# A change to a kernel

A Trainium2 kernel in Tile. Each change is traced through the code before it is run; then its result is given, and at the end why.

## The inputs

The reference program's inputs, by name, type and shape:

~~~text
L0_attn_x: float32 [16, 256, 128]
L0_attn_Wqkv: float32 [384, 128]
L0_attn_Wo: float32 [128, 128]
L0_attn_log_xi: float32 [16]
L0_attn_pi_gate_logit: float32 [16]
L0_attn_e_gate_logit: float32 [16]
L0_ffn_wg: float32 [128, 8]
L0_ffn_w_gate: float32 [8, 128, 512]
L0_ffn_w_down: float32 [8, 512, 128]
L1_attn_Wq: float32 [128, 128]
L1_attn_bq: float32 [128]
L1_attn_Wk: float32 [128, 128]
L1_attn_bk: float32 [128]
L1_attn_Wv: float32 [128, 128]
L1_attn_bv: float32 [128]
L1_attn_q_scale: float32 [8]
L1_attn_q_bias: float32 [8]
L1_attn_k_scale: float32 [8]
L1_attn_k_bias: float32 [8]
L1_attn_v_scale: float32 [8]
L1_attn_v_bias: float32 [8]
L1_attn_Wo: float32 [128, 128]
L1_attn_bo: float32 [128]
L1_ffn_W1: float32 [8, 128, 512]
L1_ffn_b1: float32 [8, 512]
L1_ffn_W2: float32 [8, 256, 128]
L1_ffn_b2: float32 [8, 128]
L1_ffn_Wr: float32 [128, 8]
L1_ffn_br: float32 [8]
~~~

## The kernel

This version passes the check below. Parts that the changes do not touch are left out, as marked.

~~~python
from contextlib import ExitStack
import math
import numpy as np
import concourse.bass as bass
import concourse.tile as tile
from concourse import mybir
from concourse._compat import with_exitstack
F32 = mybir.dt.float32
F32R = mybir.dt.float32r
BF = mybir.dt.bfloat16
I32 = mybir.dt.int32
AF = mybir.ActivationFunctionType
ALU = mybir.AluOpType
AX = mybir.AxisListType
PSUM = bass.MemoryType.PSUM
DRAM = bass.MemoryType.DRAM
T = 4096
NT = 32
D = 128
E = 8
CAP = 1024
NB = 16
S = 256
NT0 = 64
NT1 = 71
SQ8 = math.sqrt(8.0)
TWO_PI = 2.0 * math.pi
# ... lines 28 to 30 left out
RND = 12582912.0
GT = 8
LA = 14
FR = 84
TP = 3
@with_exitstack
def tile_macaron(ctx: ExitStack, tc: tile.TileContext, A, out, phases=("m0", "a0", "m0", "m1", "a1", "m1")):
    nc = tc.nc
    V, G, SC, PE, SY = nc.vector, nc.gpsimd, nc.scalar, nc.tensor, nc.sync
    cp = ctx.enter_context(tc.tile_pool(name="cp", bufs=1))
    dp = ctx.enter_context(tc.tile_pool(name="dp", bufs=1, space=DRAM))
    lp = ctx.enter_context(tc.tile_pool(name="lp", bufs=2))
    def const(name, shape, dt=F32):
        return cp.tile(shape, dt, tag=name, name=name)
    def load(name, shape=None, dt=F32):
        ap = A[name]
        t = const(name, list(shape or ap.shape), dt)
        SY.dma_start(t, ap)
        return t
    X = const("X", [128, NT, D])
    for g in range(4):
        SY.dma_start(X[:, 8 * g : 8 * g + 8, :], A["x"][g * 1024 : (g + 1) * 1024, :].rearrange("(t p) d -> p t d", p=128))
    ident = load("ident")
# ... lines 54 to 71 left out
    oneb = const("oneb", [128, 128], BF)
    G.memset(oneb, 1.0)
    XN = dp.tile([T, D], F32, tag="XN", name="XN")
    def pool(st, name, bufs, space=None, side=None):
        kw = {} if space is None else {"space": space}
        if side:
            kw["side"] = side
        return st.enter_context(tc.tile_pool(name=name, bufs=bufs, reuse_waits="tile", **kw))
    def ln_stats(pl, t0, n, shift, act):
        mv = pl.tile([128, n, 2], F32, tag="ln_mv", name="ln_mv")
        for i in range(n):
            st = pl.tile([128, 6], F32, tag="ln_st", name="ln_st")
            V.bn_stats(st, X[:, t0 + i, :])
            V.bn_aggr(mv[:, i, :], st)
        h = pl.tile([128, n], F32, tag="ln_h", name="ln_h")
        V.tensor_scalar(h, mv[:, :, 1], -0.5, -0.5e-5, ALU.mult, ALU.add)
        y = pl.tile([128, n], F32, tag="ln_r", name="ln_r")
# ... lines 89 to 91 left out
        else:
            ti = pl.tile([128, n], I32, tag="ln_i", name="ln_i")
            v = pl.tile([128, n], F32, tag="ln_v", name="ln_v")
# ... lines 95 to 97 left out
        a = pl.tile([128, n], F32, tag="ln_a", name="ln_a")
        for _ in range(1 if act else 3):
# ... lines 100 to 102 left out
        b = pl.tile([128, n], F32, tag="ln_b", name="ln_b")
        V.scalar_tensor_tensor(b, mv[:, :, 0], -1.0, y, ALU.mult, ALU.mult)
        if shift:
            V.tensor_scalar(b, b, shift, None, ALU.add)
        return y, b
    def ln_steps(pl, t0, n, shift):
        mv = pl.tile([128, n, 2], F32, tag="ln_mv", name="ln_mv")
        st = pl.tile([128, n, 6], F32, tag="ln_st", name="ln_st")
# ... lines 111 to 116 left out
        y = pl.tile([128, n], F32, tag="ln_r", name="ln_r")
        SC.activation(y, mv[:, :, 1], AF.Ln, bias=eps5)
        h = pl.tile([128, n], F32, tag="ln_h", name="ln_h")
        V.tensor_scalar(h, mv[:, :, 1], -0.5, -0.5e-5, ALU.mult, ALU.add)
        yield 1
        SC.activation(y, y, AF.Exp, scale=-0.5)
        yield 1
        a = pl.tile([128, n], F32, tag="ln_a", name="ln_a")
# ... lines 125 to 130 left out
        b = pl.tile([128, n], F32, tag="ln_b", name="ln_b")
        V.scalar_tensor_tensor(b, mv[:, :, 0], -1.0, y, ALU.mult, ALU.mult)
        yield 1
        if shift:
            V.tensor_scalar(b, b, shift, None, ALU.add)
            yield 1
        return y, b
    def drain(g):
        while True:
            try:
                next(g)
            except StopIteration as e:
                return e.value
    class Routing:
        def __init__(self, layer):
            self.layer = layer
            self.W = W0 if layer == 0 else W1
            self.nt = NT0 if layer == 0 else NT1
            self.LG = const("LG", [128, NT, E])
            self.MK = const("MK", [128, 2, NT, E], BF)
# ... lines 151 to 156 left out
            self.fidx = const("fidx", [128, 2, NT], I32)
            self.gidx = const("gidx", [128, NT1], I32)
            self.sidx = const("sidx", [128, NT1], I32)
            self.PI = const("PI", [128, 2, 2, NT0])
            self.eid = const("eid", [1, NT1], I32) if layer == 1 else None
        def r1(self, t0, n, pp, wk, act):
            sh = 1.0 / D if self.layer == 1 else 0.0
            r, b = (yield from ln_steps(wk, t0, n, sh)) if act else ln_stats(lp, t0, n, sh, act)
            xn = wk.tile([128, n, D], F32, tag="rxn", name="rxn")
            for i in range(n):
# ... lines 167 to 169 left out
            tp = pp.tile([128, n * 128], F32, tag="mx", name="rtp")
            for i in range(n):
                PE.transpose(tp[:, i * 128 : (i + 1) * 128], xn[:, i, :], ident)
            yield 1
            xT = wk.tile([128, n * 128], F32, tag="rxT", name="rxT")
            SC.activation(xT, tp, AF.Copy)
            yield TP
            pl = pp.tile([128, n, E], F32, tag="mx", name="rpl")
            for i in range(n):
                PE.matmul(pl[:, i, :], lhsT=xT[:, i * 128 : (i + 1) * 128], rhs=self.W["wr"], start=True, stop=True)
            yield 1
            SC.activation(self.LG[:, t0 : t0 + n, :], pl, AF.Copy)
            yield 1
        def r2(self, g, pp, wk):
            t = slice(g * GT, (g + 1) * GT)
            lg, MK, WW, MM = self.LG[:, t, :], self.MK[:, :, t, :], self.WW[:, :, t], self.MM[:, :, t]
            def be(a):
                return a.rearrange("p (t o) -> p t o", o=1).to_broadcast([128, GT, E])
            dsc = desc.rearrange("p (o e) -> p o e", o=1).to_broadcast([128, GT, E])
            eq = wk.tile([128, GT, E], F32, tag="eq", name="eq")
# ... lines 190 to 203 left out
            lc = pp.tile([128, 2, GT, E], F32, tag="mx", name="rlc")
            PE.matmul(lc, lhsT=trib, rhs=MK, start=True, stop=False)
            old, new = self.CS[g % 2], self.CS[1 - g % 2]
            if g:
                PE.matmul(lc, lhsT=oneb, rhs=old.rearrange("p c (o e) -> p c o e", o=1).to_broadcast([128, 2, GT, E]), start=False, stop=False)
            for i in range(GT - 1):
                PE.matmul(lc[:, :, i + 1 :, :], lhsT=oneb, rhs=MK[:, :, i : i + 1, :].to_broadcast([128, 2, GT - 1 - i, E]),
                          start=False, stop=i == GT - 2)
            ct = wk.tile([128, 2, E], F32, tag="ct", name="ct")
            yield 1
# ... lines 214 to 220 left out
            lm = wk.tile([128, 2, GT, E], F32, tag="lm", name="lm")
# ... lines 222 to 225 left out
            if self.layer == 0:
# ... lines 227 to 230 left out
                V.tensor_tensor(sl[:, 0], sl[:, 0], self.LO[:, 0, t], ALU.add)
                V.tensor_tensor(sl[:, 1], sl[:, 1], self.LO[:, 1, t], ALU.subtract)
                ov = wk.tile([128, 2, GT], F32, tag="ov", name="ov")
                V.tensor_scalar(ov, self.LO[:, :, t], float(CAP), 65536.0, ALU.is_ge, ALU.mult)
# ... lines 235 to 239 left out
        def slots(self, sl, c, t0, pp, wk):
            nt = self.nt
            k = wk.tile([128, GT], F32, tag="sk", name="sk")
            kb = wk.tile([128, GT], BF, tag="skb", name="skb")
            wb = wk.tile([128, GT], BF, tag="swb", name="swb")
# ... lines 245 to 251 left out
            def be(a, n):
                return a.rearrange("p (o t) -> p o t", o=1).to_broadcast([128, n, GT])
            oh = wk.tile([128, 128, GT], BF, tag="oh", name="oh")
            V.tensor_tensor(oh, iotx, be(wb, 128), ALU.is_equal)
            yield 1
            kv = wk.tile([128, 3, nt, GT], BF, tag="kv", name="kv")
            V.tensor_tensor(kv[:, 2], iotx[:, :nt, :], be(kb, nt), ALU.is_equal)
            yield 1
            V.tensor_tensor(kv[:, 0], kv[:, 2], be((tval0 if self.layer == 0 else tval1)[:, c, t0 : t0 + GT], nt), ALU.mult)
            SC.activation(kv[:, 1], kv[:, 2], AF.Copy, scale=pidx)
            yield 1
            ps = pp.tile([128, 2, nt], F32, tag="mx", name="rpi")
            for i in range(GT):
                PE.matmul(ps, lhsT=oh[:, :, i], rhs=kv[:, 0:2, :, i], start=i == 0, stop=i == GT - 1)
            if self.layer == 0:
                acc = self.PI[:, c]
                first = t0 == 0
            else:
                acc = self.PI.rearrange("p a b n -> p (a b n)")[:, : 2 * nt].rearrange("p (a n) -> p a n", a=2)
                first = t0 == 0 and c == 0
            yield 1
            if first:
                V.tensor_copy(acc, ps)
            else:
                V.tensor_tensor(acc, acc, ps, ALU.add)
            yield 1
            return acc
        def fin1(self, pp, wk):
            nt = self.nt
            tt = pp.tile([128, 2, E], F32, tag="mx", name="rtt")
            PE.matmul(tt, lhsT=oneb, rhs=self.cs, start=True, stop=True)
            def f32(tag, shape, pl=lp):
                return pl.tile(shape, F32, tag="f" + tag, name=tag, bufs=1)
            if self.layer == 0:
# ... lines 286 to 290 left out
                pa = f32("pa", [128, 2, nt])
                V.tensor_tensor(pa, self.PI[:, 0], self.PI[:, 1], ALU.subtract)
                V.tensor_tensor(pa, pa, sel.rearrange("p (o n) -> p o n", o=1).to_broadcast([128, 2, nt]), ALU.mult)
                V.tensor_tensor(pa, pa, self.PI[:, 1], ALU.add)
# ... lines 295 to 299 left out
            else:
# ... lines 301 to 313 left out
                bs = f32("bs", [128, 2, E])
                V.tensor_tensor(bs[:, 0], cu, te, ALU.subtract)
                V.tensor_scalar(bs[:, 0], bs[:, 0], 128.0, None, ALU.mult)
                V.tensor_tensor(bs[:, 1], bs[:, 0], n1, ALU.add)
# ... lines 318 to 331 left out
                V.tensor_copy(self.gidx[:, :nt], tk)
                cmp = f32("cmp", [1, NT1, E], wk)
                V.tensor_tensor(cmp, cu[0:1, :].rearrange("p (o e) -> p o e", o=1).to_broadcast([1, NT1, E]),
                                iot[0:1, :NT1].rearrange("p (t o) -> p t o", o=1).to_broadcast([1, NT1, E]), ALU.is_le)
                ef = f32("ef", [1, NT1])
                V.tensor_reduce(ef, cmp, AX.X, ALU.add)
                V.tensor_scalar(ef, ef, float(E - 1), None, ALU.min)
                V.tensor_copy(self.eid, ef)
                self.left = (pi, tk)
        def fin2(self):
            nt = self.nt
            def f32(tag, shape):
                return lp.tile(shape, F32, tag="f" + tag, name=tag, bufs=1)
            if self.layer == 0:
                n1, sel, pa, tk = self.left
                em = f32("em", [128, nt])
                V.tensor_scalar(em, pa[:, 0], 0.0, 65536.0, ALU.is_equal, ALU.mult)
                V.tensor_tensor(tk, tk, em, ALU.add)
                V.scalar_tensor_tensor(tk, sel, -float(T), tk, ALU.mult, ALU.add)
                V.tensor_scalar(tk, tk, float(T), None, ALU.add)
                V.tensor_copy(self.sidx[:, :nt], tk)
                t2 = f32("t2", [128, NT, E])
                V.tensor_tensor(t2, self.MK[:, 1], n1.rearrange("p (o e) -> p o e", o=1).to_broadcast([128, NT, E]), ALU.mult)
                u = f32("u", [128, 2, NT])
                V.tensor_reduce(u[:, 1], t2, AX.X, ALU.add)
                V.tensor_copy(u[:, 0], self.LO[:, 0])
                V.tensor_tensor(u[:, 1], u[:, 1], self.LO[:, 1], ALU.add)
                kp = f32("kp", [128, 2, NT])
                V.tensor_scalar(kp, u, float(CAP), None, ALU.is_lt)
                self.gates()
                V.tensor_tensor(self.gk, self.gk, kp, ALU.mult)
                V.tensor_scalar(u, self.SL, 0.0, float(E * CAP - 1), ALU.max, ALU.min)
                V.tensor_copy(self.fidx, u)
            else:
                pi, tk = self.left
                em = f32("em", [128, nt])
                V.tensor_scalar(em, pi[:, 0], 0.0, 65536.0, ALU.is_equal, ALU.mult)
                V.tensor_tensor(tk, tk, em, ALU.add)
                V.tensor_scalar(em, pi[:, 0], 0.0, float(T), ALU.is_lt, ALU.mult)
                V.tensor_tensor(tk, tk, em, ALU.add)
                V.tensor_copy(self.sidx[:, :nt], tk)
                self.gates()
                V.tensor_copy(self.fidx, self.SL)
        def gates(self):
            dd = lp.tile([128, NT], F32, tag="dd", name="dd", bufs=1)
            V.tensor_tensor(dd, self.MM[:, 1], self.MM[:, 0], ALU.subtract)
            SC.activation(dd, dd, AF.Tanh, scale=0.5)
            V.tensor_scalar(self.gk[:, 0], dd, -0.25, 0.25, ALU.mult, ALU.add)
            V.tensor_scalar(self.gk[:, 1], dd, 0.25, 0.25, ALU.mult, ALU.add)
        def alone(self, comb):
            with ExitStack() as st:
                pp = pool(st, "rps", 6, PSUM)
                wk = pool(st, "rwk", 2)
                for g in range(NT // GT):
                    for s in range(GT // 4):
                        t0 = g * GT + 4 * s
                        for i in range(4):
                            comb(t0 + i, wk)
                        drain(self.r1(t0, 4, pp, wk, False))
                    drain(self.r2(g, pp, wk))
                self.fin1(pp, wk)
        def last(self):
            with ExitStack() as st:
                pp = pool(st, "fps", 4, PSUM)
                wk = pool(st, "fwk", 2)
                self.fin1(pp, wk)
    def experts(R, scatter, prep=None):
        layer, W = R.layer, R.W
        dst = W["Y"] if scatter else W["EO"]
        key = f"rows{len(groups)}"
        groups.append(key)
        rows = []
        with ExitStack() as st:
            ps = pool(st, "eps", 1, PSUM)
            wk = pool(st, "ewk", 2)
            def emit_rows(eo, j0, n):
                if not scatter:
                    SY.dma_start(dst[j0 * 128 : (j0 + n) * 128, :].rearrange("(t p) d -> p t d", p=128), eo[:, :n, :])
                    return
                for i in range(n):
                    ins = G.indirect_dma_start(out=dst, out_offset=bass.IndirectOffsetOnAxis(ap=R.sidx[:, j0 + i : j0 + i + 1], axis=0),
                                               in_=eo[:, i, :], in_offset=None, bounds_check=2 * T - 1, oob_is_err=False).ins
                    if rows:
                        tc.declare_no_dep(ins, group=key, reason="the rows of two slots are never the same")
                    tc.add_to_no_dep_group(key, ins)
                    rows.append(ins)
            def gather(gx, j0, n):
                for i in range(n):
                    G.indirect_dma_start(out=gx[:, i, :], out_offset=None, in_=XN,
                                         in_offset=bass.IndirectOffsetOnAxis(ap=R.gidx[:, j0 + i : j0 + i + 1], axis=0))
            first = True
            if layer == 0:
                for q in range(NT0 // 4):
                    e = q // 2
                    gx = wk.tile([128, 4, D], F32, tag="gx", name="gx", bufs=3)
                    gather(gx, 4 * q, 4)
                    tp = ps.tile([128, 512], F32, tag="tp", name="tp", bufs=2)
                    for i in range(4):
                        PE.transpose(tp[:, i * 128 : (i + 1) * 128], gx[:, i, :], ident)
                    xh = wk.tile([128, 512], F32R, tag="xh", name="xh")
                    SC.activation(xh, tp, AF.Copy)
                    xl = wk.tile([128, 512], F32R, tag="xl", name="xl")
                    V.tensor_tensor(xl, tp, xh.bitcast(F32), ALU.subtract)
                    hs = []
                    for f in range(4):
                        ph = ps.tile([128, 512], F32, tag="ph", name="ph", bufs=3)
                        wh = W["gh"][:, e, f * 128 : (f + 1) * 128]
                        wl = W["gl"][:, e, f * 128 : (f + 1) * 128]
                        PE.matmul(ph, lhsT=wh, rhs=xh, start=True, stop=False)
                        PE.matmul(ph, lhsT=wl, rhs=xh, start=False, stop=False)
                        PE.matmul(ph, lhsT=wh, rhs=xl, start=False, stop=True)
                        ge = wk.tile([128, 512], F32, tag="ge", name="ge")
                        SC.activation(ge, ph, AF.Gelu)
                        hh = wk.tile([128, 512], F32R, tag="hh", name="hh", bufs=5)
                        V.tensor_copy(hh, ge)
                        hl = wk.tile([128, 512], F32R, tag="hl", name="hl", bufs=5)
                        V.tensor_tensor(hl, ge, hh.bitcast(F32), ALU.subtract)
                        hs.append((hh, hl))
                    if first:
                        R.fin2()
                        first = False
                    if prep is not None and q % 2 == 1:
                        prep(q // 2, ps, wk)
                    po = ps.tile([128, 512], F32, tag="po", name="po")
                    for f in range(4):
                        hh, hl = hs[f]
                        PE.matmul(po, lhsT=W["dh"][:, e, f, :], rhs=hh, start=f == 0, stop=False)
                        PE.matmul(po, lhsT=W["dl"][:, e, f, :], rhs=hh, start=False, stop=False)
                        PE.matmul(po, lhsT=W["dh"][:, e, f, :], rhs=hl, start=False, stop=f == 3)
                    oT = wk.tile([128, 512], F32, tag="oT", name="oT")
                    SC.activation(oT, po, AF.Copy)
                    tq = ps.tile([128, 4, D], F32, tag="tq", name="tq", bufs=2)
                    for i in range(4):
                        PE.transpose(tq[:, i, :], oT[:, i * 128 : (i + 1) * 128], ident)
                    eo = wk.tile([128, 4, D], F32, tag="eo", name="eo")
                    SC.activation(eo, tq, AF.Copy)
                    emit_rows(eo, 4 * q, 4)
            else:
                lastmm = []
                for j0 in range(0, NT1, 2):
                    n = min(2, NT1 - j0)
                    gx = wk.tile([128, 2, D], F32, tag="gx", name="gx", bufs=4)
                    gather(gx, j0, n)
                    tp = ps.tile([128, 256], F32, tag="tp", name="tp", bufs=2)
                    for i in range(n):
                        PE.transpose(tp[:, i * 128 : (i + 1) * 128], gx[:, i, :], ident)
                    xh = wk.tile([128, 256], F32R, tag="xh", name="xh")
                    SC.activation(xh[:, : n * 128], tp[:, : n * 128], AF.Copy)
                    xl = wk.tile([128, 256], F32R, tag="xl", name="xl")
                    V.tensor_tensor(xl[:, : n * 128], tp[:, : n * 128], xh.bitcast(F32)[:, : n * 128], ALU.subtract)
                    eo = wk.tile([128, 2, D], F32, tag="eo", name="eo", bufs=3)
                    for i in range(n):
                        j = j0 + i
                        if len(lastmm) >= 3:
                            with tc.issue_after(lastmm[-3]):
                                r = PE.value_load(R.eid[0:1, j : j + 1], min_val=0, max_val=E - 1)
                        else:
                            r = PE.value_load(R.eid[0:1, j : j + 1], min_val=0, max_val=E - 1)
                        ph = ps.tile([128, 512], F32, tag="ph", name="ph", bufs=3)
                        xs = slice(i * 128, (i + 1) * 128)
                        PE.matmul(ph, lhsT=xh[:, xs], rhs=W["w1h"][:, bass.ds(r, 1), :], start=True, stop=False)
                        PE.matmul(ph, lhsT=xh[:, xs], rhs=W["w1l"][:, bass.ds(r, 1), :], start=False, stop=False)
                        PE.matmul(ph, lhsT=xl[:, xs], rhs=W["w1h"][:, bass.ds(r, 1), :], start=False, stop=True)
                        sa = wk.tile([128, 256], F32, tag="sa", name="sa")
                        SC.activation(sa, ph[:, 0:256], AF.Silu)
                        ac = wk.tile([128, 256], F32, tag="ac", name="ac")
                        V.tensor_tensor(ac, ph[:, 256:512], sa, ALU.mult)
                        ta = ps.tile([128, 256], F32, tag="ta", name="ta")
                        for f in range(2):
                            PE.transpose(ta[:, f * 128 : (f + 1) * 128], ac[:, f * 128 : (f + 1) * 128], ident)
                        aT = wk.tile([128, 256], F32, tag="aT", name="aT")
                        SC.activation(aT, ta, AF.Copy)
                        po = ps.tile([128, D], F32, tag="po", name="po", bufs=2)
                        for f in range(2):
                            PE.matmul(po, lhsT=aT[:, f * 128 : (f + 1) * 128], rhs=W["w2"][:, bass.ds(r, 1), f, :], start=f == 0, stop=False)
                        lastmm.append(PE.matmul(po, lhsT=oneb[0:3, :], rhs=W["b2"][:, bass.ds(r, 1), :], start=False, stop=True).ins)
                        V.tensor_copy(eo[:, i, :], po)
                    if first:
                        R.fin2()
                        first = False
                    emit_rows(eo, j0, n)
        gk, fidx = R.gk, R.fidx
        class Gather:
            def fetch(self, t, pl):
                rw = pl.tile([128, 2, D], F32, tag="rw", name="rw", bufs=4)
                for c in range(2):
                    G.indirect_dma_start(out=rw[:, c, :], out_offset=None, in_=dst, in_offset=bass.IndirectOffsetOnAxis(ap=fidx[:, c, t : t + 1], axis=0))
                return rw
            def add(self, t, c, rw, pool):
                if pool:
                    G.tensor_scalar(rw[:, c, :], rw[:, c, :], gk[:, c, t : t + 1], 0.0, ALU.mult, ALU.add)
                    G.tensor_tensor(X[:, t, :], X[:, t, :], rw[:, c, :], ALU.add)
                else:
                    V.scalar_tensor_tensor(X[:, t, :], rw[:, c, :], gk[:, c, t : t + 1], X[:, t, :], ALU.mult, ALU.add)
        held = {}
        def combine_scatter(t, pl):
            if t % 4 == 0:
                y = pl.tile([128, 2, 4, D], F32, tag="yl", name="yl")
                for c in range(2):
                    ld = SY.dma_start(y[:, c], dst[c * T + t * 128 : c * T + (t + 4) * 128, :].rearrange("(t p) d -> p t d", p=128)).ins
                    for i in rows:
                        tc.add_manual_dep(ld, i.name, mybir.DependencyInfo(mybir.DependencyClass.Sync, mybir.DependencyReason.DATA), reason="rows")
                held["y"] = y
            for c in range(2):
                V.scalar_tensor_tensor(X[:, t, :], held["y"][:, c, t % 4, :], gk[:, c, t : t + 1], X[:, t, :], ALU.mult, ALU.add)
        return combine_scatter if scatter else Gather()
    Y = dp.tile([2 * T, D], F32, tag="Y", name="Y")
    W0 = {"Y": Y, "EO": dp.tile([NT0 * 128, D], F32, tag="EO0", name="EO0")}
    W1 = {"Y": Y, "EO": dp.tile([NT1 * 128, D], F32, tag="EO1", name="EO1")}
    AT = {}
    def prep_consts():
        trif = lp.tile([128, 128], F32, tag="cm", name="trif", bufs=1)
        SY.dma_start(trif, A["tri"])
        V.tensor_copy(trib, trif)
    def prep_w0(w0p):
        for nm in ("gh", "gl"):
            W0[nm] = w0p.tile([128, E, 512], F32R, tag=nm, name=nm)
        for nm in ("dh", "dl"):
            W0[nm] = w0p.tile([128, E, 4, D], F32R, tag=nm, name=nm)
        with ExitStack() as st:
            sp = pool(st, "sw0", 4)
            z = sp.tile([128, 1024], F32, tag="zero", name="zero", bufs=1)
            for e in range(E):
                s = sp.tile([128, 1024], F32, tag="ws0", name="ws0")
                SY.dma_start(s[:, :512], A["w_gate"][:, e, :])
                SY.dma_start(s[:, 512:], A["w_down"][:, e, :])
                for hi, lo, src in ((W0["gh"][:, e, :], W0["gl"][:, e, :], s[:, :512]),
                                    (W0["dh"][:, e].rearrange("p a b -> p (a b)"), W0["dl"][:, e].rearrange("p a b -> p (a b)"), s[:, 512:])):
                    SC.activation(hi, src, AF.Copy)
                    G.tensor_tensor(lo, src, hi.bitcast(F32), ALU.subtract)
            G.memset(z, 0.0)
            for k in range(8):
                SY.dma_start(Y[k * 1024 : (k + 1) * 1024, :].rearrange("(p t) d -> p (t d)", p=128), z)
    def prep_w1_small():
        W1["wr"] = const("wr1", [128, E])
        W1["b2"] = const("b2p", [3, E, D], BF)
        with ExitStack() as st:
            pp, sp = pool(st, "pw1", 2, PSUM), pool(st, "sw1", 1)
            G.memset(om, 1.0 / 128.0)
            w = sp.tile([128, E], F32, tag="wrr", name="wrr")
            SY.dma_start(w, A["Wr"])
            bb = sp.tile([128, E], F32, tag="brr", name="brr")
            SY.dma_start(bb, A["br"].to_broadcast([128, E]))
            p = pp.tile([128, E], F32, tag="p", name="p")
            PE.matmul(p, lhsT=om, rhs=w, start=True, stop=True)
            V.tensor_tensor(w, w, bb, ALU.add)
            V.tensor_tensor(W1["wr"], w, p, ALU.subtract)
            split3(sp, W1["b2"].rearrange("p e d -> p (e d)"), A["b2"], E * D)
    def open_w1(w1p):
        W1["w2"] = w1p.tile([128, E, 2, D], F32, tag="w2", name="w2")
        SY.dma_start(W1["w2"], A["W2"])
        for nm in ("w1h", "w1l"):
            W1[nm] = w1p.tile([128, E, 512], F32R, tag=nm, name=nm)
    def prep_w1(e, pp, sp):
        w = sp.tile([128, 512], F32, tag="w1w", name="w1w")
        SY.dma_start(w, A["W1"][:, e, :])
        bb = sp.tile([128, 512], F32, tag="w1b", name="w1b")
        SY.dma_start(bb, A["b1"][:, e, :].to_broadcast([128, 512]))
        p = pp.tile([128, 512], F32, tag="tp", name="w1p", bufs=2)
        PE.matmul(p, lhsT=om, rhs=w, start=True, stop=True)
        V.tensor_tensor(w, w, bb, ALU.add)
        V.tensor_tensor(w, w, p, ALU.subtract)
        SC.activation(W1["w1h"][:, e, :], w, AF.Copy)
        V.tensor_tensor(W1["w1l"][:, e, :], w, W1["w1h"][:, e, :].bitcast(F32), ALU.subtract)
    def split3(sp, dst, src, n):
        sel = sp.tile([3, 3], F32, tag="sel3", name="sel3")
        SY.dma_start(sel, A["sel3"])
        b = sp.tile([3, n], F32, tag="s3b", name="s3b")
        SY.dma_start(b, src.to_broadcast([3, n]))
        acc = sp.tile([3, n], F32, tag="s3a", name="s3a")
        q = sp.tile([3, n], BF, tag="s3q", name="s3q")
        for k in range(3):
# ... lines 604 to 608 left out
            if k < 2:
                V.tensor_tensor(b, b, q, ALU.subtract)
        V.tensor_copy(dst, acc)
    def prep_attn(kind):
        if "sel" not in AT:
            AT["sel"] = load("xsel")
        AT[f"ED{kind}"] = [dp.tile([2, 128, 4, S], F32R, tag=f"ED{kind}{i}", name=f"ED{kind}{i}") for i in range(2)]
        if "EM" not in AT:
            AT["EM"] = [dp.tile([16, S], F32R, tag=f"EM{i}", name=f"EM{i}") for i in range(2)]
        prep_a0() if kind == 0 else prep_a1()
    def prep_a0():
# ... lines 620 to 623 left out
        with tc.tile_pool(name="pa0", bufs=1, reuse_waits="tile") as sp:
            col = sp.tile([128, 8], F32, tag="col", name="col")
            SY.dma_start(col, A["hcol"])
            sg = sp.tile([128, 2], F32, tag="sg", name="sg")
            SC.activation(sg, col[:, 1:3], AF.Sigmoid)
            th = sp.tile([128, S], F32, tag="th", name="th")
            SY.dma_start(th, A["thb"])
            V.tensor_scalar(th, th, sg[:, 0:1], None, ALU.mult)
            for dst, sh in ((sin, 0.0), (cos, 0.25)):
                k = sp.tile([128, S], F32, tag="k", name="k")
# ... lines 634 to 636 left out
                r = sp.tile([128, S], F32, tag="r", name="r")
# ... lines 638 to 640 left out
                if sh:
                    V.tensor_scalar(r, r, math.pi / 2, None, ALU.add)
                V.tensor_scalar(r, r, 3.1415925, -3.1415925, ALU.min, ALU.max)
                SC.activation(dst, r, AF.Sin)
            V.tensor_scalar(sin, sin, col[:, 3:4], None, ALU.mult)
            c = sp.tile([128, 1], F32, tag="c", name="c")
            xi = sp.tile([128, 1], F32, tag="xi", name="xi")
# ... lines 648 to 653 left out
            pos = sp.tile([128, S], F32, tag="pos", name="pos")
            SY.dma_start(pos, A["pos"])
            cj = sp.tile([128, S], F32, tag="cj", name="cj")
            V.tensor_scalar(cj, pos, c, None, ALU.mult)
            hi = sp.tile([128, S], F32R, tag="hi", name="hi")
            V.tensor_copy(hi, cj)
            V.tensor_tensor(cj, cj, hi.bitcast(F32), ALU.subtract)
            se = AT["sel"]
            for k, (a0, a1, a2) in enumerate(((3, 4, 5), (0, 1, 2))):
                e = sp.tile([128, S], F32, tag="e", name="e")
                V.tensor_scalar(e, hi.bitcast(F32), se[:, a1 : a1 + 1], se[:, a0 : a0 + 1], ALU.mult, ALU.add)
                er = sp.tile([128, S], F32R, tag=f"er{k}", name=f"er{k}")
# ... lines 666 to 668 left out
        cm = lp.tile([128, 256], F32, tag="cm", name="cm", bufs=1)
# ... lines 670 to 672 left out
    def prep_a1():
# ... lines 674 to 677 left out
        with tc.tile_pool(name="pa1", bufs=1, reuse_waits="tile") as sp, tc.tile_pool(name="pp1", bufs=1, space=PSUM, reuse_waits="tile") as pp:
            for n in ("wq1", "wk1", "wv1"):
                w = AT[n].rearrange("p (h d) -> p h d", d=8)
                m = sp.tile([128, 16], F32, tag="m", name="m")
                V.tensor_reduce(m, w, AX.X, ALU.add)
                V.tensor_scalar(m, m, 0.125, None, ALU.mult)
                V.tensor_tensor(w, w, m.rearrange("p (h o) -> p h o", o=1).to_broadcast([128, 16, 8]), ALU.subtract)
            b3 = sp.tile([1, 48, 8], F32, tag="b3", name="b3")
            SY.dma_start(b3.rearrange("p h d -> p (h d)"), A["bqkv"])
            m = sp.tile([1, 48], F32, tag="mb", name="mb")
            V.tensor_reduce(m, b3, AX.X, ALU.add)
            V.tensor_scalar(m, m, 0.125, None, ALU.mult)
            V.tensor_tensor(b3, b3, m.rearrange("p (h o) -> p h o", o=1).to_broadcast([1, 48, 8]), ALU.subtract)
            bd = dp.tile([1, 512], F32, tag="bd", name="bd")
            SY.dma_start(bd[:, :384], b3.rearrange("p h d -> p (h d)"))
            split3(sp, AT["b3"], bd[:, :384], 384)
            vsb = sp.tile([128, 2], F32, tag="vsb", name="vsb")
            SY.dma_start(vsb, A["vsb"])
            p = pp.tile([1, 128], F32, tag="pb", name="pb")
            PE.matmul(p, lhsT=vsb[:, 1:2], rhs=AT["wo1"], start=True, stop=True)
            bo = sp.tile([1, 128], F32, tag="bo", name="bo")
            SY.dma_start(bo, A["bo"])
# ... lines 700 to 704 left out
            for k, a0 in enumerate((7, 6)):
                er = sp.tile([128, S], F32R, tag=f"er{k}", name=f"er{k}")
# ... lines 707 to 709 left out
    def attn(kind, combine, R):
        causal = kind == 0
        ED, EM = AT[f"ED{kind}"], AT["EM"]
        PW = 384 if causal else 512
        NV, NQ = 3, 3
        st = ExitStack()
        ps = pool(st, "aps", 7, PSUM)
        pl = pool(st, "apl", 1, PSUM)
        mxp = ps
        wk = pool(st, "awk", 1)
        w2 = pool(st, "aw2", 2)
        Va = [wk.tile([128, 2, 544], F32, tag=f"Va{i}", name=f"Va{i}") for i in range(NV)]
        def values(va):
            return va.rearrange("p i (u c) -> p (i u) c", u=2)[:, :, :256].rearrange("p a (h c) -> p a h c", c=32)
        QZ = [wk.tile([128, 4, 2, S], F32R, tag=f"QZ{i}", name=f"QZ{i}") for i in range(NQ)]
        for i in range(NV):
# ... lines 726 to 730 left out
        def mx(shape, name):
            return mxp.tile(shape, F32, tag="mx", name=name)
        def front(b):
            B, t0 = bs[b], 2 * b
            if combine is not None:
                rows = [combine.fetch(t0 + i, w2) for i in range(2)]
                yield 5
                for c in range(2):
                    for i in range(2):
                        combine.add(t0 + i, c, rows[i], c == 1 and not causal)
                    yield 1
            while clock[0] < 16 * b - 71:
                yield 1
            r, bb = yield from ln_steps(w2, t0, 2, 0.0)
            xn = wk.tile([128, 2, D], F32, tag="xn", name="xn")
            for i in range(2):
# ... lines 747 to 750 left out
            yield TP
            tp = mx([128, S], "tp")
            for i in range(2):
                PE.transpose(tp[:, i * 128 : (i + 1) * 128], xn[:, i, :], ident)
            yield 1
            xT = w2.tile([128, S], F32, tag="xT", name="xT", bufs=3)
            SC.activation(xT, tp, AF.Copy)
            yield TP
            while clock[0] < 16 * b - 54:
                yield 1
            p = mx([128, 2, S], "pqk")
            q = wk.tile([128, 2, S], F32, tag="q", name="q")
            q1 = wk.tile([128, 2, S], F32, tag="q1", name="q1")
            q2 = wk.tile([128, 2, S], F32, tag="q2", name="q2")
            def qk(p, c, w):
                PE.matmul(p[:, c, :], lhsT=AT[w], rhs=xT, start=True, stop=kind == 0)
                if kind == 1:
                    PE.matmul(p[:, c, :], lhsT=AT["b3"][:, c * 128 : (c + 1) * 128], rhs=oneb[0:3, 0:1].to_broadcast([3, S]), start=False, stop=True)
            qk(p, 0, f"wq{kind}")
            yield 1
# ... lines 771 to 784 left out
            else:
                SC.activation(q, p, AF.Copy)
                yield 1
                SC.activation(q1, q, AF.Square)
                yield TP
                pv = mx([128, 2, S], "pv")
                PE.matmul(pv, lhsT=AT["bm"], rhs=q1, start=True, stop=True)
                yield 1
                SC.activation(q2, pv, AF.Ln, bias=eps6)
# ... lines 794 to 798 left out
                for c, nm in enumerate("qk"):
                    G.tensor_scalar(q[:, c, :], q[:, c, :], AT[nm + "s"], AT[nm + "b"], ALU.mult, ALU.add)
            gens.append([0, fv(b, xT)])
            yield 2
            hl = wk.tile([128, 2, 2, S], F32R, tag="hl", name="hl")
            h2 = hl.bitcast(F32)
            SC.activation(hl[:, 0], q, AF.Copy)
            yield 1
            ed = ED[b % 2].bitcast(F32)
            SY.dma_start(ed[:, :, 0, :].rearrange("c p t -> p c t"), h2[:, 0])
            SY.dma_start(ed[1, :, 2, :], h2[:, 0, 1])
            G.tensor_tensor(hl[:, 1], q, h2[:, 0], ALU.subtract)
            yield 2
            SY.dma_start(ed[0, :, 1:3, :], h2[:, :, 0])
# ... lines 813 to 818 left out
            kt = wk.tile([128, 4, S], F32R, tag="kT", name="kT", bufs=3)
            for j in range(4):
                rows = slice(32 * j, 32 * j + 32)
                SY.dma_start(qz[rows, :, j % 2, :].bitcast(F32), er[0][rows])
            SY.dma_start(kt.bitcast(F32), er[1])
            B["qT"], B["kT"] = qz, kt
        def fv(b, xT):
# ... lines 826 to 829 left out
            for i in range(2):
                PE.matmul(p[:, i, :], lhsT=xT[:, i * 128 : (i + 1) * 128], rhs=AT[f"wv{kind}"], start=True, stop=kind == 0)
                if kind == 1:
                    PE.matmul(p[:, i, :], lhsT=oneb[0:3, :], rhs=AT["b3"][:, 256:384], start=False, stop=True)
            yield 1
            o, src = values(va)[:, :, :, 0:8], p.rearrange("p i (u h d) -> p (i u) h d", u=2, d=8)
            if kind == 0:
                SC.activation(o, src, AF.Copy)
                return
            vs = wk.tile([128, 32, 8], F32, tag="vs", name="vs")
            vv = wk.tile([128, 32, 8], F32, tag="vv", name="vv")
            SC.activation(vv, p.rearrange("p i (h d) -> p (i h) d", d=8), AF.Copy)
            src = vv.rearrange("p (a h) d -> p a h d", a=4)
            yield 1
            SC.activation(vs, vv, AF.Square)
            yield 1
            vr = w2.tile([128, 32], F32, tag="vr", name="vr")
# ... lines 847 to 853 left out
        def pass_a(b, k):
            hg, v = divmod(k, 2)
            B = bs[b]
            QT, KT = B["qT"], B["kT"]
            if k == 0:
                B["MX"] = w2.tile([128, 2, 16], F32, tag="MX", name="MX")
                if causal:
                    B["M3"] = w2.tile([128, 16, 3], F32, tag="M3", name="M3")
            sa = [ps.tile([128, 512], F32, tag="mx", name="sa") for _ in range(2)]
            for blk in range(2):
                for u in range(2):
                    rows = slice(64 * u, 64 * u + 64)
                    if causal:
                        qs, n = (128, 256) if blk == 0 else (0, 128)
                        PE.matmul(sa[u][:, 256 * blk : 256 * blk + n], lhsT=QT[rows, hg, v, qs : qs + 128], rhs=KT[rows, hg, :n],
                                  start=blk == 0, stop=False)
                    else:
                        PE.matmul(sa[u][:, 256 * blk : 256 * blk + 256], lhsT=QT[rows, hg, v, 128 * blk : 128 * blk + 128],
                                  rhs=KT[rows, hg, :], start=True, stop=True)
            if causal:
                for u in range(2):
                    PE.matmul(sa[u][:, 128:384], lhsT=idb, rhs=AT["cmb"], start=False, stop=True)
            def red(u):
                h = 8 * u + 4 * v + hg
                if causal:
                    V.tensor_reduce(B["M3"][:, h, :], sa[u][:, :384].rearrange("p (b k) -> p b k", k=128), AX.X, ALU.max)
                else:
                    V.tensor_reduce(B["MX"][:, :, h], sa[u].rearrange("p (b k) -> p b k", k=256), AX.X, ALU.max)
            return red
        def maxima(b):
            B = bs[b]
            QT, MX = B["qT"], B.pop("MX")
# ... lines 886 to 894 left out
            ng = w2.tile([16, S], F32R, tag="ng", name="ng")
# ... lines 896 to 902 left out
        def pass_b(b, k):
            hg, v = divmod(k, 2)
            B = bs[b]
            QT, KT = B["qT"], B["kT"]
            sb = [ps.tile([128, 512], F32, tag="mx", name="sb") for _ in range(2)]
# ... lines 908 to 913 left out
            pr = wk.tile([128, 2, PW], F32, tag="P", name="pr", bufs=6)
            B[hg, v] = pr
            def ex(u):
                SC.activation(pr[:, u, :], sb[u][:, :PW], AF.Exp, scale=1.0 / SQ8)
                if causal and u == 1:
                    for kt in range(2):
                        w = pr[:, :, 256 * kt : 256 * kt + 128]
                        G.affine_select(w, w, pattern=[[0, 2], [1, 128]], compare_op=ALU.is_ge, fill=0.0, base=0, channel_multiplier=-1)
            return ex
        def av(b, hg, kt):
            B, va = bs[b], Va[b % NV]
            g2, u = divmod(hg, 2)
            if hg == 0 and kt == 0:
                B["po"] = pl.tile([128, 2, S], F32, tag="po", name="po")
# ... lines 928 to 936 left out
        def evac(b, g2):
            B = bs[b]
            if g2 == 0:
                B["oT"] = wk.tile([128, 2, S], F32, tag="oT", name="oT")
            SC.activation(B["oT"][:, g2, :], B["po"][:, g2], AF.Copy)
        def back(b):
# ... lines 943 to 950 left out
            rc = w2.tile([128, 32], F32, tag="rc", name="rc")
            V.reciprocal(rc, pv[:, :, 8])
            on = wk.tile([128, 32, 8], F32, tag="on", name="on")
# ... lines 954 to 960 left out
            oN = wk.tile([128, S], F32, tag="oN", name="oN")
# ... lines 962 to 1029 left out
    pend, R = nothing, None
    n0 = sum(p == "m0" for p in phases)
    ready = set()
    def get_ready(ph):
        if ph in ready:
            return
        ready.add(ph)
        if ph == "m0":
            prep_w0(w0p)
        elif ph == "m1":
            prep_w1_small()
        else:
            prep_attn(int(ph[1]))
    def w1_all():
        open_w1(pool(w1st, "w1p", 1))
        with ExitStack() as st:
            pp, sp = pool(st, "ppw", 1, PSUM), pool(st, "spw", 2)
            for e in range(E):
                prep_w1(e, pp, sp)
    for i, ph in enumerate(phases):
        nxt = phases[i + 1] if i + 1 < len(phases) else ""
        if ph[0] == "m":
# ... lines 1052 to 1054 left out
            if R is None:
                R = Routing(layer)
# ... lines 1057 to 1073 left out
            R = None
        else:
            get_ready(ph)
            R = None
            if nxt[:1] == "m":
                get_ready(nxt)
                R = Routing(int(nxt[1]))
# ... lines 1081 to 1090 left out
def prep(inputs):
# ... lines 1092 to 1096 left out
    d["iota"] = np.tile(np.arange(128, dtype=f), (128, 1))
    d["pidx"] = np.arange(128, dtype=f)[:, None]
    d["desc"] = np.tile(8 - np.arange(8, dtype=f), (128, 1))
# ... lines 1100 to 1102 left out
    d["tval"] = np.tile(np.stack([np.stack([tv, tv]), np.stack([tv, -tv])]), (128, 1, 1, 1))
# ... lines 1104 to 1131 left out
    d["pos"] = np.tile(pos, (128, 1))
    e8 = p % 8
    xs = np.zeros((128, 8), f)
# ... lines 1135 to 1155 left out
_INS = ["x", "ident", "iota", "pidx", "desc", "tri", "rank", "tval", "sel3", "wg", "w_gate", "w_down", "W1", "b1", "W2", "b2", "Wr", "br",
        "wq0", "wqs0", "wk0", "wks0", "wv0", "wo0", "hcol", "thb", "pos", "xsel", "cmask",
        "wq1", "wk1", "wv1", "wo1", "qs", "qb", "ks", "kb", "bqkv", "bo", "vsb", "bm"]
def kernel(**inputs):
# ... lines 1160 to 1164 left out
    for name in _INS:
        arrays[f"in_{name}_dram"] = d[name]
        A[name] = nc.dram_tensor(f"in_{name}_dram", d[name].shape, mybir.dt.from_np(d[name].dtype), kind="ExternalInput").ap()
    out = nc.dram_tensor("out_0_dram", (T, D), F32, kind="ExternalOutput").ap()
# ... lines 1169 to 1173 left out
~~~

## The check

Each version is built for the chip and then run in the instruction-level simulator with its race detector on. The run must end, and the outputs must be finite and agree with the reference within bounds. A version can fail by a data race, a semaphore race, a deadlock, NaN or inf, wrong values, a read of memory that it has not written, or a refusal by the build. The simulator fills memory that was never written with NaN and refuses most reads of bytes that still belong to an earlier tile. Tile gives a tile its slot at its first write; tiles of one tag take their slots in the order in which the code first writes them, while other ready work may be reordered; a deadlock over slots is found when the kernel is built.

## Change 1, to the kernel above

~~~diff
--- before.py
+++ after.py
@@ -467,49 +467,77 @@
                     SC.activation(eo, tq, AF.Copy)
                     emit_rows(eo, 4 * q, 4)
             else:
-                lastmm = []
-                for j0 in range(0, NT1, 2):
-                    n = min(2, NT1 - j0)
-                    gx = wk.tile([128, 2, D], F32, tag="gx", name="gx", bufs=4)
-                    gather(gx, j0, n)
-                    tp = ps.tile([128, 256], F32, tag="tp", name="tp", bufs=2)
-                    for i in range(n):
-                        PE.transpose(tp[:, i * 128 : (i + 1) * 128], gx[:, i, :], ident)
-                    xh = wk.tile([128, 256], F32R, tag="xh", name="xh")
-                    SC.activation(xh[:, : n * 128], tp[:, : n * 128], AF.Copy)
-                    xl = wk.tile([128, 256], F32R, tag="xl", name="xl")
-                    V.tensor_tensor(xl[:, : n * 128], tp[:, : n * 128], xh.bitcast(F32)[:, : n * 128], ALU.subtract)
-                    eo = wk.tile([128, 2, D], F32, tag="eo", name="eo", bufs=3)
-                    for i in range(n):
-                        j = j0 + i
-                        if len(lastmm) >= 3:
-                            with tc.issue_after(lastmm[-3]):
-                                r = PE.value_load(R.eid[0:1, j : j + 1], min_val=0, max_val=E - 1)
-                        else:
-                            r = PE.value_load(R.eid[0:1, j : j + 1], min_val=0, max_val=E - 1)
+                with tc.manual_schedule():
+                    NP = (NT1 + 1) // 2
+                    st1 = [dict() for _ in range(NP)]
+                    def tiles(p):
+                        return range(min(2, NT1 - 2 * p))
+                    def fetch(p):
+                        gx = wk.tile([128, 2, D], F32, tag="gx", name="gx", bufs=6)
+                        gather(gx, 2 * p, len(tiles(p)))
+                        st1[p]["gx"] = gx
+                    def turn(p):
+                        gx, w = st1[p].pop("gx"), 128 * len(tiles(p))
+                        tp = ps.tile([128, 256], F32, tag="tp", name="tp", bufs=2)
+                        for i in tiles(p):
+                            PE.transpose(tp[:, i * 128 : (i + 1) * 128], gx[:, i, :], ident)
+                        xh = wk.tile([128, 256], F32R, tag="xh", name="xh")
+                        SC.activation(xh[:, :w], tp[:, :w], AF.Copy)
+                        xl = wk.tile([128, 256], F32R, tag="xl", name="xl")
+                        V.tensor_tensor(xl[:, :w], tp[:, :w], xh.bitcast(F32)[:, :w], ALU.subtract)
+                        st1[p]["x"] = xh, xl
+                        st1[p]["act"] = []
+                    def up(p, i):
+                        xh, xl = st1[p]["x"]
+                        xs = slice(i * 128, (i + 1) * 128)
+                        r = PE.value_load(R.eid[0:1, 2 * p + i : 2 * p + i + 1], min_val=0, max_val=E - 1)
                         ph = ps.tile([128, 512], F32, tag="ph", name="ph", bufs=3)
-                        xs = slice(i * 128, (i + 1) * 128)
-                        PE.matmul(ph, lhsT=xh[:, xs], rhs=W["w1h"][:, bass.ds(r, 1), :], start=True, stop=False)
-                        PE.matmul(ph, lhsT=xh[:, xs], rhs=W["w1l"][:, bass.ds(r, 1), :], start=False, stop=False)
-                        PE.matmul(ph, lhsT=xl[:, xs], rhs=W["w1h"][:, bass.ds(r, 1), :], start=False, stop=True)
+                        wh, wl = W["w1h"][:, bass.ds(r, 1), :], W["w1l"][:, bass.ds(r, 1), :]
+                        PE.matmul(ph, lhsT=xh[:, xs], rhs=wh, start=True, stop=False)
+                        PE.matmul(ph, lhsT=xh[:, xs], rhs=wl, start=False, stop=False)
+                        PE.matmul(ph, lhsT=xl[:, xs], rhs=wh, start=False, stop=True)
                         sa = wk.tile([128, 256], F32, tag="sa", name="sa")
                         SC.activation(sa, ph[:, 0:256], AF.Silu)
-                        ac = wk.tile([128, 256], F32, tag="ac", name="ac")
+                        ac = wk.tile([128, 256], F32, tag="ac", name="ac", bufs=4)
                         V.tensor_tensor(ac, ph[:, 256:512], sa, ALU.mult)
+                        st1[p]["act"].append((ac, r))
+                    def across(p, i):
+                        ac, r = st1[p]["act"][i]
                         ta = ps.tile([128, 256], F32, tag="ta", name="ta")
                         for f in range(2):
                             PE.transpose(ta[:, f * 128 : (f + 1) * 128], ac[:, f * 128 : (f + 1) * 128], ident)
-                        aT = wk.tile([128, 256], F32, tag="aT", name="aT")
-                        SC.activation(aT, ta, AF.Copy)
+                        aT = wk.tile([128, 2, 128], F32, tag="aT", name="aT", bufs=4)
+                        SC.activation(aT.rearrange("p f t -> p (f t)"), ta, AF.Copy)
+                        st1[p]["act"][i] = aT, r
+                    def down(p, i):
                         po = ps.tile([128, D], F32, tag="po", name="po", bufs=2)
+                        aT, r = st1[p]["act"][i]
                         for f in range(2):
-                            PE.matmul(po, lhsT=aT[:, f * 128 : (f + 1) * 128], rhs=W["w2"][:, bass.ds(r, 1), f, :], start=f == 0, stop=False)
-                        lastmm.append(PE.matmul(po, lhsT=oneb[0:3, :], rhs=W["b2"][:, bass.ds(r, 1), :], start=False, stop=True).ins)
+                            PE.matmul(po, lhsT=aT[:, f, :], rhs=W["w2"][:, bass.ds(r, 1), f, :], start=f == 0, stop=False)
+                        PE.matmul(po, lhsT=oneb[0:3, :], rhs=W["b2"][:, bass.ds(r, 1), :], start=False, stop=True)
+                        if i == 0:
+                            st1[p]["eo"] = wk.tile([128, 2, D], F32, tag="eo", name="eo", bufs=4)
+                        eo = st1[p]["eo"]
                         V.tensor_copy(eo[:, i, :], po)
-                    if first:
-                        R.fin2()
-                        first = False
-                    emit_rows(eo, j0, n)
+                        if i == len(tiles(p)) - 1:
+                            emit_rows(eo, 2 * p, i + 1)
+                    for p in range(4):
+                        fetch(p)
+                    turn(0)
+                    for t in range(NT1 + 3):
+                        p, i = divmod(t, 2)
+                        if i == 0 and p + 4 < NP:
+                            fetch(p + 4)
+                        if t < NT1:
+                            up(p, i)
+                        if t >= 3:
+                            down(*divmod(t - 3, 2))
+                        if i == 0 and p + 1 < NP:
+                            turn(p + 1)
+                        if t == 0:
+                            R.fin2()
+                        if 1 <= t <= NT1:
+                            across(*divmod(t - 1, 2))
         gk, fidx = R.gk, R.fidx
         class Gather:
             def fetch(self, t, pl):
~~~

### Trace

1. Hunks, in diff order; there is one, in the layer-1 branch of `experts`.
   - The loop body, `lastmm` and `tc.issue_after` go; `with tc.manual_schedule():` encloses a pipeline.
   - `fetch`: tag `gx`, bufs 4 to 6, reads `XN` through `R.gidx`.
   - `turn`: PSUM `tp`, SBUF `xh`, `xl`; fills `st1[p]["x"]` and `["act"]`.
   - `up`: register `r`, PSUM `ph`, SBUF `sa`, `ac` (bufs 2 to 4).
   - `across`: PSUM `ta`, SBUF `aT`, now `[128, 2, 128]`, bufs 4.
   - `down`: PSUM `po`, SBUF `eo` (bufs 3 to 4), then `emit_rows`.
   - Driver loop over `range(NT1 + 3)`; `R.fin2()` moves to t=0.

2. First trips by hand.
   - Before the loop: fetch 0, 1, 2, 3; turn 0.
   - t=0: fetch 4, up(0,0), turn 1, fin2.
   - t=1: up(0,1), across(0,0).
   - t=2: fetch 5, up(1,0), turn 2, across(0,1).
   - t=3: up(1,1), down(0,0), across(1,0).
   - t=4: fetch 6, up(2,0), down(0,1) with emit of rows 0 and 1, turn 3, across(1,1).
   Each tile s has up at t=s, across at s+1, down at s+3. The list entry holds `(ac, r)` when `across` reads it and `(aT, r)` when `down` reads it. The data order is right.

3. Last trips. `NP` is 36 and `tiles(35)` is `range(1)`. Fetch stops at p=31, which fetches 35; turn(35) comes at t=68. t=70 gives up(35,0), t=71 gives `across(*divmod(70, 2))` = (35,0), and t=73 gives down(35,0). There `i == len(tiles(p)) - 1` is 0 == 0, so `emit_rows(eo, 70, 1)` writes one tile. `eo` is made because i is 0. At t=71, 72 and 73 no up is called, and `p + 1 < NP` stops a turn. In turn(35), w=128 and only `xh[:, :128]` is written; up(35,0) reads `xs` 0:128. The second half is never read.

4. Does any slot wait point forward in the written order, making a deadlock?
   - `gx`, 6 slots: fetch(6) at t=4 reuses pair 0, whose last reader turn(0) is already written. In general fetch(p+4) at t=2p needs pair p-2, turned at t=2p-6.
   - `xh`, `xl`, 2 slots: turn(p+1) at t=2p takes the slot of pair p-1, last read by up(p-1,1) at t=2p-1. For p=1 that is turn(2) at t=2 after up(0,1) at t=1. Closed.
   - `tp`, 2 slots: both readers of the old tile are inside its own turn.
   - `ph`, 3 slots, and `sa`, 2 slots: all accesses lie inside one `up`.
   - `ac`, 4 slots: up(t) needs tile t-4, read at t-3.
   - `ta`, 1 slot: the copy that reads it directly follows in `across`.
   - `aT`, 4 slots: across of s at s+1 needs s-4, read by down at s-1.
   - `po`, 2 slots: copied out in the same `down`.
   - `eo`, 4 slots: pair p first written at t=2p+3 needs pair p-4, emitted at t=2p-4.
   Every reuse waits only on accesses earlier in program order, so engines that keep that order always have an earliest instruction able to run. No cycle is found.

5. PSUM: `tp` 2, `ph` 3, `ta` 1, `po` 2 are 8 banks; the largest tile, `[128, 512]` fp32, is exactly 2 KiB. The Trainium skill gives eight 2 KiB banks per partition, so it fits exactly. Do interleaved accumulation groups clear each other's bits? The `ph` group is three consecutive matmuls and the `po` group three, in separate banks; neither is split by another group of its bank. The bits are safe.

6. Is the late read of `r` stale? `up` loads it at t and `down` uses it at t+3 in `W["w2"][:, bass.ds(r, 1), f, :]`. `up(t)` precedes `down(t-3)`, so four values are live, against three under the removed `issue_after(lastmm[-3])`. Each call makes its own `r`, carried in `st1`; nothing in the printed lines rewrites it. Register allocation is handled below Tile. One more live value, with its derived offsets, is a modest rise; the size of the register file is not printed, so a small build risk remains, not a fault in the code.

7. Does removing `issue_after` remove a data wait? It added only an issue-order edge on PE. `R.eid` is written by `V.tensor_copy(self.eid, ef)` in `fin1`, and the tile dependency of `value_load` on it stays. No semaphore protection goes with the block.

8. `fin2` and its consumers. `R.sidx` is written by `V.tensor_copy(self.sidx[:, :nt], tk)` at t=0; the first `emit_rows` is at t=4. `gk` and `fidx` are used after the branch. `gather` needs only `gidx`, which `fin1` writes. The fin2 inputs `pi, tk` come from `self.left`, set in `fin1` for layer 1. VectorE meets the fin2 work after turn(1), and its Tanh on ScalarE waits only for the earlier `dd` subtraction. No reader precedes its writer.

9. Operands. `aT.rearrange("p f t -> p (f t)")` is `[128, 256]`, matching `ta`; `aT[:, f, :]` is the same 128 columns as the old `aT[:, f * 128 : (f + 1) * 128]`. `wh` and `wl` keep the old expressions. ScalarE and VectorE may read PSUM; GpSimd only issues indirect DMAs here. `eo[:, i, :]` is written for i=0 and i=1 before the two-row emit, so no unwritten row leaves.

10. Scatter ordering. The scatters keep `declare_no_dep`, and the same `rows` list feeds `combine_scatter`. Slots of a pair still map to distinct rows. Gathers read `XN` and scatters write `dst`, so no new overlap arises in DRAM.

11. SBUF growth: `gx` +2 KiB, `ac` +2, `aT` +2, `eo` +1, 7 KiB in all, giving 24 KiB for this `wk`. The full total cannot be formed from the printed lines. The layer-0 branch uses 46 KiB in its own `wk`, or 54 KiB where `prep` adds `w1w` and `w1b`, beside 64 KiB of `W0` weights, against 40 KiB of layer-1 weights, so layer 1 is the lighter phase by the visible figures.

12. Names: `tiles`, `fetch`, `turn`, `up`, `across`, `down` take `p` as a parameter, so the loop variable cannot leak in. `first` is unused in this branch now, and `lastmm` has no reader left. `tc.manual_schedule` is not among the printed uses; its behaviour is left unassumed beyond written order.

13. Weighing. No ordering, slot, bound or value fault was found. The riskiest new access is `down` reading `aT` and `r` three steps after `up`; four `aT` slots and the replacement `st1[p]["act"][i] = aT, r` at s+1 close it. What remains is build risk: the fourth live register, the 7 KiB and the scheduling context. The forecast is a pass.

Verdict before the run: it passes the check (chance of passing: 82 in 100).

### Result

The version passed the check.

## Why change 1 passed

A near version read memory that it had not written, or went out of bounds:

~~~text
RuntimeError: Attempt to read data for sbuf tensor sidx_13306 (id: 2097) accessed memory that's potentially conflicting with
  - sidx_9995 (line 44, id: 1548)
~~~

From that version to this one:

~~~diff
--- before.py
+++ after.py
@@ -510,36 +510,33 @@
                         SC.activation(aT.rearrange("p f t -> p (f t)"), ta, AF.Copy)
                         st1[p]["act"][i] = aT, r
-                    def down(p):
-                        n = len(tiles(p))
-                        po = ps.tile([128, 2, D], F32, tag="po", name="po", bufs=2)
-                        for i in tiles(p):
-                            ac, r = st1[p]["act"][i]
-                            for f in range(2):
-                                PE.matmul(po[:, i, :], lhsT=ac[:, f, :], rhs=W["w2"][:, bass.ds(r, 1), f, :], start=f == 0, stop=False)
-                            PE.matmul(po[:, i, :], lhsT=oneb[0:3, :], rhs=W["b2"][:, bass.ds(r, 1), :], start=False, stop=True)
-                        eo = wk.tile([128, 2, D], F32, tag="eo", name="eo", bufs=3)
-                        SC.activation(eo[:, :n, :], po[:, :n, :], AF.Copy)
-                        emit_rows(eo, 2 * p, n)
+                    def down(p, i):
+                        po = ps.tile([128, D], F32, tag="po", name="po", bufs=2)
+                        aT, r = st1[p]["act"][i]
+                        for f in range(2):
+                            PE.matmul(po, lhsT=aT[:, f, :], rhs=W["w2"][:, bass.ds(r, 1), f, :], start=f == 0, stop=False)
+                        PE.matmul(po, lhsT=oneb[0:3, :], rhs=W["b2"][:, bass.ds(r, 1), :], start=False, stop=True)
+                        if i == 0:
+                            st1[p]["eo"] = wk.tile([128, 2, D], F32, tag="eo", name="eo", bufs=4)
+                        eo = st1[p]["eo"]
+                        V.tensor_copy(eo[:, i, :], po)
+                        if i == len(tiles(p)) - 1:
+                            emit_rows(eo, 2 * p, i + 1)
                     for p in range(4):
                         fetch(p)
                     turn(0)
-                    for p in range(NP + 1):
-                        if p + 4 < NP:
+                    for t in range(NT1 + 3):
+                        p, i = divmod(t, 2)
+                        if i == 0 and p + 4 < NP:
                             fetch(p + 4)
-                        if p < NP:
-                            up(p, 0)
-                        if p:
-                            for i in tiles(p - 1)[1:]:
-                                across(p - 1, i)
-                        if p + 1 < NP:
+                        if t < NT1:
+                            up(p, i)
+                        if t >= 3:
+                            down(*divmod(t - 3, 2))
+                        if i == 0 and p + 1 < NP:
                             turn(p + 1)
-                        if p < NP and len(tiles(p)) > 1:
-                            up(p, 1)
-                        if p < NP:
-                            across(p, 0)
-                        if p:
-                            down(p - 1)
-                        if p == 1:
+                        if t == 0:
                             R.fin2()
+                        if 1 <= t <= NT1:
+                            across(*divmod(t - 1, 2))
         gk, fidx = R.gk, R.fidx
         class Gather:
~~~

The pipeline could most easily have broken on `R.sidx`. `fin2` writes it with `V.tensor_copy(self.sidx[:, :nt], tk)`, and the scatter in `emit_rows` uses it for its row offsets. Tile takes dependencies from the written order, and `sidx` is a one-slot tag in `cp` (`bufs=1`), made anew by each `Routing`. The scatter must therefore be written after `fin2`.

The near version broke this. In its loop `down(p - 1)` stood before `if p == 1: R.fin2()`, so at p=1 `down(0)` called `emit_rows(eo, 0, 2)` ahead of the only write of that layer's `sidx`. The message says so: the read of `sidx_13306` met bytes still belonging to `sidx_9995`, likely an earlier `Routing`'s tile. The check's rule is that a tile gets its slot at its first write and that most reads of bytes still belonging to an earlier tile are refused.

Here `if t == 0: R.fin2()` is written at t=0, while the first `emit_rows` comes from `down(0, 1)` at t=4. The kernel before the change was protected by `R.fin2()` standing just above `emit_rows(eo, j0, n)`.

Slot reuse also looks only backward: for `aT`, across of tile s needs tile s-4, read by `down` two steps earlier. PSUM is 2+3+1+2 = 8 banks.

The trace in hindsight. The forecast was right. Step 8 decided it: `fin2` at t=0, first `emit_rows` at t=4, which is exactly the order the near version lacked. Step 13 ranked the `aT` and `r` reads as riskier, though the near run points to `sidx`. Recounted and right: 36 pairs, the last `down` at t=73, the slot distances in step 4, 8 banks, four live registers against three, 7 KiB growth to 24 KiB. The pass settles, for this build, the doubts on the fourth register, the space and `tc.manual_schedule`. Step 10's claim that a pair's slots map to distinct rows rests on the code's stated reason and left-out routing lines. A chip run: not run.

To carry over. When a loop is re-pipelined around a setup call such as `fin2`, find the first trip that reads each tile it writes (`sidx`, used by `emit_rows`) and check that the call is written before that trip's read, not merely in the same trip.
